# A change to a kernel

A Trainium2 kernel in Tile. Each change is traced through the code before it is run; then its result is given, and at the end why.

## The kernel

This version passes the check below. Parts that the changes do not touch are left out, as marked.

~~~python
import math
from contextlib import ExitStack
import concourse.bass as bass
import concourse.tile as tile
from concourse import mybir
from concourse.bass import ds
from concourse.masks import make_identity
from concourse._compat import with_exitstack
F32 = mybir.dt.float32
BF16 = mybir.dt.bfloat16
I32 = mybir.dt.int32
AF = mybir.ActivationFunctionType
ALU = mybir.AluOpType
AX = mybir.AxisListType
PSUM = bass.MemoryType.PSUM
DRAM = bass.MemoryType.DRAM
P = 128
KS = 19
NO_NODE = 1 << 20
MASKED = -1.0e30
FLOOR = -1.0e29
EPS = 1e-5
# ... lines 23 to 28 stand in the diff
GP = 4
STEP = 135
LEAD = 4
WIDE = 191
BITS = 6
# ... lines 34 to 49 stand in the diff
    x: bass.AP,
    src: bass.AP,
    dst: bass.AP,
    edge_type: bass.AP,
    w_rel: bass.AP,
    w_root: bass.AP,
    bias: bass.AP,
    wv: bass.AP,
    bv: bass.AP,
    wq: bass.AP,
    bq: bass.AP,
    wk: bass.AP,
    bk: bass.AP,
    out: bass.AP,
    spare: bass.AP,
):
    nc = tc.nc
    N, D = x.shape
    E = src.shape[0]
    L, R = w_rel.shape[0], w_rel.shape[1]
    KH = D // P
    NT = -(-N // P)
    BP = -(-E // (P * KS))
    EP = BP * KS
    NB = P * BP
    HX = D + 1
    groups = [list(range(g, min(g + 4, NT))) for g in range(0, NT, 4)]
    def rows(t: int) -> int:
        return min(P, N - t * P)
    consts = ctx.enter_context(tc.tile_pool(name="consts", bufs=1))
    dram = ctx.enter_context(tc.tile_pool(name="dram", bufs=1, space=DRAM))
    accp = ctx.enter_context(tc.tile_pool(name="accp", bufs=1))
# ... lines 82 to 84 left out
    nc.gpsimd.iota(iota_n, pattern=[[1, P]], base=0, channel_multiplier=0,
# ... lines 86 to 88 left out
    etab = dram.tile([NB + P, 3 * KS], I32)
    xr = dram.tile([N, R * D], F32)
    hx = dram.tile([N, HX], F32)
    xr_rows = xr.rearrange("n (r e) -> (n r) e", e=D)
    first0 = consts.tile([1, NT], I32)
    first = consts.tile([1, NT], I32)
    span_i = consts.tile([1, 1], I32)
    with tc.tile_pool(name="prep", bufs=1) as prep, \
            tc.tile_pool(name="prep_ps", bufs=1, space=PSUM) as prep_ps:
        def load_edges(name: str, a: bass.AP, fill: int):
            s = prep.tile([P, EP], I32, name=name)
# ... lines 100 to 113 left out
        et = prep.tile([P, BP, 3, KS], I32)
        nc.vector.scalar_tensor_tensor(et[:, :, 0, :], src_s, float(R), typ_s,
                                       op0=ALU.mult, op1=ALU.add)
        nc.vector.tensor_copy(et[:, :, 1, :], src_s)
        nc.vector.tensor_copy(et[:, :, 2, :], dst_s)
        nc.sync.dma_start(etab[0:NB, :].rearrange("(p b) w -> p (b w)", b=BP),
                          et.rearrange("p b s k -> p (b s k)"))
        pad = prep.tile([P, 3 * KS], I32)
        nc.vector.memset(pad[:, :2 * KS], 0)
        nc.vector.memset(pad[:, 2 * KS:], NO_NODE)
        nc.sync.dma_start(etab[NB:NB + P, :], pad)
# ... lines 125 to 132 left out
        for t_, base, step, n, mult in ((begins, 0, P, NT, 0), (ends, P, P, NT, 0),
                                        (up, 1, 1, BP, BP), (down, NB, -1, BP, -BP)):
            nc.gpsimd.iota(t_, pattern=[[step, n]], base=base, channel_multiplier=mult,
                           allow_small_or_imprecise_dtypes=True)
        shape = [P, NT, BP]
# ... lines 138 to 165 left out
    def windows(body):
        nc.vector.tensor_copy(first, first0)
        with tc.For_i(0, span, P):
            with tc.tile_pool(name="ewp", bufs=4) as ewp:
                for t in range(NT):
                    at = nc.sync.value_load(first[0:1, t:t + 1], min_val=0, max_val=NB)
# ... lines 172 to 184 left out
    def load_x(pool, ts: list[int]):
        xt = pool.tile([P, 4, D], F32, name="xt")
# ... lines 187 to 216 left out
    with tc.tile_pool(name="weights", bufs=2) as wp:
# ... lines 218 to 227 left out
        def transform(pool, ps_pool, t: int, ht: bass.AP, weights):
            wr, wo, bb = weights
            xs = pool.tile([P, R * D], F32, name="xs")
            for g in range(R // 2):
# ... lines 232 to 235 left out
                to = xs[:, 2 * g * D:(2 * g + 2) * D]
# ... lines 237 to 246 left out
        with tc.tile_pool(name="tw", bufs=2) as tw, \
                tc.tile_pool(name="tps", bufs=2, space=PSUM) as tps:
            for ts in groups:
                xt = load_x(tw, ts)
# ... lines 251 to 253 left out
        for l in range(L):
            if l + 1 < L:
                weights = load_weights(l + 1)
            with tc.tile_pool(name="sw", bufs=2) as sw, \
                    tc.tile_pool(name="sps", bufs=2, space=PSUM) as sps:
                def add_messages(t: int, ew, local):
                    msg = sw.tile([P, KS, D], F32, name="msg", bufs=1)
                    for j in range(KS):
                        gather(msg[:, j, :], xr_rows, ew[:, j:j + 1])
                    hot = sw.tile(by_edge, F32, name="hot")
# ... lines 264 to 271 left out
            if l + 1 < L:
                with tc.tile_pool(name="tw", bufs=2) as tw, \
                        tc.tile_pool(name="tps", bufs=2, space=PSUM) as tps:
# ... lines 275 to 282 left out
    for to, of in ((bv_s, bv), (wq_s, wq), (wk_s, wk)):
# ... lines 284 to 286 left out
    for to, of in ((bq_s, bq), (bk_s, bk)):
# ... lines 288 to 295 left out
    with tc.tile_pool(name="hw", bufs=3) as hw, \
            tc.tile_pool(name="hps", bufs=2, space=PSUM) as hps:
        for ts in groups:
            xt = load_x(hw, ts)
# ... lines 300 to 319 left out
    with tc.tile_pool(name="aw", bufs=2) as aw, \
            tc.tile_pool(name="aps", bufs=2, space=PSUM) as aps:
        chunks = [list(range(g, min(g + 4, KS))) for g in range(0, KS, 4)]
        def attend(t: int, ew, local):
# ... lines 324 to 333 left out
            for js in chunks:
                pq = aps.tile([P, 4, P], F32, name="pq", bufs=3)
                for i, j in enumerate(js):
# ... lines 337 to 352 left out
            nc.vector.tensor_scalar(s, s, corr, part, op0=ALU.mult, op1=ALU.add)
            po = aps.tile([P, D], F32, name="po")
            for js in chunks:
                pe = aps.tile([P, 4, P], F32, name="pe", bufs=3)
                for i, j in enumerate(js):
                    nc.tensor.transpose(pe[:, i, :], c[:, j * P:(j + 1) * P], ident)
                ex = aw.tile([P, 4, P], F32, name="ex", bufs=3)
                if js[0] % 8:
                    nc.scalar.copy(ex[:, :len(js), :], pe[:, :len(js), :])
                else:
                    nc.vector.tensor_copy(ex[:, :len(js), :], pe[:, :len(js), :])
                for i, j in enumerate(js):
# ... lines 365 to 367 left out
            nc.vector.scalar_tensor_tensor(v, v, corr, po, op0=ALU.mult, op1=ALU.add)
# ... lines 369 to 371 left out
    for ts in groups:
        for t in ts:
            nc.vector.scalar_tensor_tensor(val[:, t, :], val[:, t, :], s_n[:, t:t + 1],
                                           acc[:, t, :], op0=ALU.mult, op1=ALU.add)
# ... lines 376 to 400 left out
):
    nc = tc.nc
    N, D = x.shape
    E = src.shape[0]
    L, R = w_rel.shape[0], w_rel.shape[1]
    KH = D // P
    HX = D + 1
    NT = -(-N // P)
    NG = E // GE
    REST = E - NG * GE
    KR = -(-math.ceil(REST * (1 - N / E) + 4) // P) if REST else 0
    NC = NG * GK + KR
    PB = GP * GK
    NB = -(-NC // PB)
    NW = -(-(NC - LAST) // CW) + 1
    NLONG = NC - LAST - (NW - 1) * (CW - 1)
    NS = NW - 1 - NLONG
# ... lines 418 to 427 stand in the diff
    keep = ctx.enter_context(tc.tile_pool(name="keep", bufs=1))
    dram = ctx.enter_context(tc.tile_pool(name="tables", bufs=1, space=DRAM))
    ident = keep.tile([P, P], F32)
    make_identity(nc, ident)
    up_s = keep.tile([P, WMAX], F32)
    nc.gpsimd.iota(up_s, pattern=[[1, WMAX]], base=0, channel_multiplier=0,
                   allow_small_or_imprecise_dtypes=True)
    eps = keep.tile([P, 1], F32)
    nc.vector.memset(eps, EPS)
    tab = [dram.tile([N + P, 3 * D], BF16, name=f"tab{i}") for i in range(L)]
    hx = dram.tile([N + P, HX], F32, name="hx")
    xa = dram.tile([N + P, D], F32, name="xa")
    src_t = keep.tile([P, NC], I32)
    seg = keep.tile([P, NC], F32)
    seg_p = keep.tile([P, NW], F32)
    loc = keep.tile([P, NC], F32)
    loc_p = keep.tile([P, NW], F32)
    own = keep.tile([P, NC], BF16)
# ... lines 446 to 451 stand in the diff
    def by_window(a: bass.AP):
        return [(slice(w, w + n), a[:, c:c + n * k].rearrange("p (t k) -> p t k", k=k), k)
                for w, n, c, k in runs]
    def in_front(a: bass.AP):
        for w, n, c, k in runs:
            i = 0 if w else 1
            yield (slice(w + i, w + n), a[:, c - 1 + i * k:c + (n - 1) * k:k])
    raw_k = [n // 2 for n in sizes]
    raws = ctx.enter_context(tc.tile_pool(name="raws", bufs=1)).tile([P, NW, 1, D], F32)
    first = ctx.enter_context(ExitStack())
    nw = first.enter_context(tc.tile_pool(name="nw", bufs=3))
    with tc.tile_pool(name="prep", bufs=1) as prep, \
            tc.tile_pool(name="prep_ps", bufs=1, space=PSUM) as prep_ps:
        WL = WIDE + 2
        LB = NG // GP
        def load_edges(name: str, a: bass.AP, front: int, fill: int, eng):
            s = prep.tile([PB, NB, WL], I32, name=name)
            nc.vector.memset(s[:, 0, :LEAD], front)
            nc.vector.memset(s[:, LB, :], fill)
            def load(to: bass.AP, g: int, i: int, dims):
                at = a.offset + g * GE + i * STEP - LEAD
                eng.dma_start(to, bass.AP(tensor=a.tensor, offset=at, ap=dims))
# ... lines 474 to 491 left out
        first_d = prep.tile([PB, NB], I32)
# ... lines 493 to 498 left out
        dst_r = load_edges("dst_r", dst, -1, N, nc.sync)
        typ_r = load_edges("typ_r", edge_type, 0, 0, nc.scalar)
        src_r = load_edges("src_r", src, -1, N, nc.scalar)
        col = prep.tile([PB, 8], F32)
        nc.gpsimd.iota(lane, pattern=[[0, 1]], base=0, channel_multiplier=1,
                       allow_small_or_imprecise_dtypes=True)
        place, t0 = col[:, 0:1], col[:, 1:2]
        nc.vector.tensor_copy(place, lane[:PB])
        for h in range(1, GP):
            nc.vector.tensor_scalar(t0, lane[:PB], h * GK - 0.5, -float(GK), op0=ALU.is_ge,
                                    op1=ALU.mult)
            nc.vector.tensor_add(place, place, t0)
        not_first = prep.tile([PB, 1], I32)
        nc.vector.tensor_scalar(not_first, place, 0.5, -1.0, op0=ALU.is_ge, op1=ALU.mult)
        not_last = prep.tile([PB, 1], I32)
# ... lines 514 to 517 left out
        nc.vector.tensor_scalar(off, place, float(STEP - P), float(-LEAD - OWN), op0=ALU.mult,
                                op1=ALU.add)
        low = prep.tile([PB, NB], I32)
        nc.vector.tensor_scalar(low, first_d, off, None, op0=ALU.add)
        dif = prep.tile([PB, NB, WIDE + 1], I32)
        nc.vector.tensor_tensor(dif, dst_r[:, :, 1:], dst_r[:, :, :WIDE + 1], ALU.subtract)
        ahead = prep.tile([PB, NB, WIDE], I32)
        nc.vector.tensor_tensor(ahead, dst_r[:, :, :WIDE],
                                low.unsqueeze(2).to_broadcast([PB, NB, WIDE]), ALU.subtract)
        tag = prep.tile([PB, NB, WIDE + 1], I32, name="tag")[:, :, :WIDE]
        nc.vector.scalar_tensor_tensor(tag, ahead, 8.0, typ_r[:, :, :WIDE], op0=ALU.mult,
                                       op1=ALU.add)
        nxt = prep.tile([PB, NB, WIDE], I32, name="nxt")
        nc.vector.scalar_tensor_tensor(nxt, typ_r[:, :, 1:WIDE + 1], 1.0, dif[:, :, 1:],
                                       op0=ALU.add, op1=ALU.mult)
        nc.vector.scalar_tensor_tensor(tag, nxt, 512.0, tag, op0=ALU.mult, op1=ALU.add)
# ... lines 534 to 536 left out
        some = prep.tile([PB, NB, WIDE], I32)
# ... lines 538 to 540 left out
        for part, m in ((slice(0, LEAD), not_first),
                        (slice(GE - (GK - 1) * STEP + LEAD, WIDE), not_last)):
            w_ = word[0][:, :, part]
            nc.vector.tensor_tensor(w_, w_, m.unsqueeze(2).to_broadcast(
                [PB, NB, part.stop - part.start]), ALU.bitwise_and)
        nc.vector.tensor_scalar(some[:, LB, :], dst_r[:, LB, :WIDE], float(N), -1.0,
# ... lines 547 to 549 left out
        with tc.tile_pool(name="moves", bufs=1, space=PSUM) as mps:
            n = WIDE
            for k in range(BITS):
                a, z = word[k % 2], word[(k + 1) % 2]
                m = mps.tile([PB, NB, WIDE + 1], I32, name="m")
# ... lines 555 to 564 left out
        for name, shift, mask in (("src", 14, (1 << 13) - 1), ("at", 0, (OWN + 63) * 8),
                                  ("rel", 0, 7), ("own", 9, 15)):
            i_ = prep.tile([PB, NB, P], I32, name="i_", bufs=2)
            nc.vector.tensor_scalar(i_, done, shift, mask, op0=ALU.logical_shift_right,
                                    op1=ALU.bitwise_and)
            f = prep.tile([PB, NB, P], F32, name=f"{name}_f")
            nc.scalar.copy(f, i_)
            parts_f[name] = f
        def turned(name: str):
            for b in range(0, NB, 4):
                pt = prep_ps.tile([P, 4 * PB], F32, name="turn", bufs=3)
                c0, c1 = b * PB, min((b + 4) * PB, NC)
                for i in range(b, min(b + 4, NB)):
                    n = min(PB, NC - i * PB)
                    nc.tensor.transpose(pt[:, (i - b) * PB:(i - b) * PB + n],
                                        parts_f[name][:n, i, :], ident[:n, :n])
                yield pt[:, :c1 - c0], slice(c0, c1)
        for pt, cs in turned("src"):
            nc.vector.tensor_scalar_min(src_t[:, cs], pt, float(N - 1))
        for t in range(NW):
# ... lines 585 to 588 left out
        low_f = prep.tile([PB, NB], F32)
        nc.vector.tensor_scalar_mul(low_f, low, float(R))
        diag = prep.tile([PB, NB, PB], F32)
        nc.vector.tensor_tensor(
            diag[:PB], ident[:PB, :PB].unsqueeze(1).to_broadcast([PB, NB, PB]),
            low_f[:PB].unsqueeze(2).to_broadcast([PB, NB, PB]), ALU.mult)
        ones = prep.tile([P, P], F32)
        nc.vector.memset(ones, 1.0)
        low_b = prep.tile([P, NC], F32, name="low_b")
        flat = diag.rearrange("p b c -> p (b c)")
        for c0 in range(0, NC, 4 * PB):
            c1 = min(c0 + 4 * PB, NC)
            pb = prep_ps.tile([P, 4 * PB], F32, name="turn", bufs=3)
            nc.tensor.matmul(pb[:, :c1 - c0], ones[:PB], flat[:PB, c0:c1], start=True, stop=True)
            nc.scalar.copy(low_b[:, c0:c1], pb[:, :c1 - c0])
        dst_t = prep.tile([P, NC], F32)
        seg_t = prep.tile([P, NC], F32)
        for pt, cs in turned("at"):
            nc.vector.tensor_tensor(dst_t[:, cs], pt, low_b[:, cs], ALU.add)
        for pt, cs in turned("rel"):
            nc.vector.tensor_tensor(seg_t[:, cs], pt, dst_t[:, cs], ALU.add)
        for pt, cs in turned("own"):
            nc.scalar.copy(own[:, cs], pt)
        front = prep.tile([1, NW], F32)
        nc.vector.memset(front[:, 0:1], -1.0)
        for at, view, k in by_window(dst_t):
            nc.vector.tensor_scalar_mul(base[:, at], view[0:1, :, 0], 1.0 / R)
# ... lines 616 to 626 stand in the diff
        wides = {}
        for n in ranges:
            lows[n] = prep.tile([P, n], F32, name=f"lows{n}")
            lows_n[n] = keep.tile([P, n], F32, name=f"lows_n{n}")
# ... lines 631 to 639 stand in the diff
            shape = [P, at.stop - at.start, n]
# ... lines 641 to 648 stand in the diff
                                    ALU.subtract)
        nc.vector.memset(loc_p[:, 0:1], -1.0)
        nc.vector.memset(seg_p[:, 0:1], -1.0)
        for at, view in in_front(dst_t):
# ... lines 653 to 663 stand in the diff
        def at_most(a: bass.AP, most: float):
            v = next(vs)
            v = viol[:a.shape[0], v:v + 1]
            nc.vector.tensor_reduce(v, a, AX.X if len(a.shape) == 2 else AX.XY, ALU.max)
            nc.vector.tensor_scalar_add(v, v, -(most + 0.5))
        def at_least(a: bass.AP, least: float):
            v = next(vs)
            v = viol[:a.shape[0], v:v + 1]
            nc.vector.tensor_reduce(v, a, AX.X if len(a.shape) == 2 else AX.XY, ALU.min)
            nc.vector.tensor_scalar(v, v, -1.0, least - 0.5, op0=ALU.mult, op1=ALU.add)
        def count_of():
            i = next(ns)
            return counts[:, i:i + 1]
        at_most(over, -1.0)
        scr = prep.tile([P, NC], F32, name="low_b")
        nc.vector.scalar_tensor_tensor(scr, seg, float(-4 * OWN), seg, op0=ALU.is_gt, op1=ALU.mult)
        at_least(scr, 0.0)
        wide = prep.tile([PB, NB, WIDE], F32, name="nxt")
        least = prep.tile([PB, NB, WIDE + 1], F32, name="tag")
        nc.scalar.activation(least, dif, AF.Relu, scale=-1.0, accum_out=count_of())
        nc.scalar.activation(least, dif, AF.Relu, bias=minus[:PB], accum_out=count_of())
# ... lines 685 to 687 left out
        nc.vector.scalar_tensor_tensor(wide, dif[:, :, :WIDE], 1.0, dif[:, :, 1:], op0=ALU.mult,
                                       op1=ALU.mult, accum_out=count_of())
        nc.vector.tensor_scalar_add(counts, counts, -0.5)
        for rows_, bs in ((PB, slice(0, LB)), (NG % GP * GK + KR, slice(LB, LB + 1))):
            at_least(ahead[:rows_, bs, 0], float(OWN))
            at_most(ahead[:rows_, bs, WIDE - 1], float(OWN + (1 << BITS) - 1))
        end = GE - 1 - (GK - 1) * STEP + LEAD
        for rows_, bs in ((PB, slice(0, LB)), (NG % GP * GK, slice(LB, LB + 1))):
            if rows_:
                t_ = prep.tile([PB, NB], F32, name="t_", bufs=2)
                nc.vector.tensor_scalar(t_[:rows_, bs], ahead[:rows_, bs, end], -1.0,
                                        float(OWN + end - (P - 1)), op0=ALU.mult, op1=ALU.add)
                nc.vector.tensor_scalar(t_[:rows_, bs], t_[:rows_, bs], is_last[:rows_], None,
                                        op0=ALU.mult)
# ... lines 702 to 707 stand in the diff
        row = prep.tile([1, NW], F32)
        nc.vector.tensor_sub(row[:, :NW - 1], base[:, 1:], base[:, :NW - 1])
        at_most(row[:, :NW - 1], float(P))
        at_most(base[:, 0:1], 0.0)
        at_most(base[:, NW - 2:NW - 1], float(N - P))
        at_most(base[:, NW - 1:NW], float(N - 1))
        at_least(base[:, NW - 1:NW], float(N - spans[LAST]))
        bad = prep.tile([P, 1], F32)
        nc.vector.tensor_reduce(bad, viol, AX.X, ALU.max)
        bad_ps = prep_ps.tile([P, P], F32)
        nc.tensor.transpose(bad_ps, bad.to_broadcast([P, P]), ident)
        bad_m = prep.tile([1, 1], F32)
        nc.vector.tensor_reduce(bad_m, bad_ps[0:1, :], AX.X, ALU.max)
        bad_f = prep.tile([1, 1], F32)
# ... lines 722 to 724 left out
        nc.vector.tensor_add(lane_w, lane, base_b[:, NW - 1:NW])
        nc.vector.tensor_copy(last_i, lane_w)
        nc.vector.tensor_scalar_min(lane_w, lane_w, float(N - 1))
        nc.vector.tensor_copy(last_c, lane_w)
    def moments(pool, xt: bass.AP, n: int, m: int = P):
        mv = pool.tile([P, 4, 2], F32, name="mv")
        for i in range(n):
            st = pool.tile([P, 6], F32, name="st")
            nc.vector.bn_stats(st[:m], xt[:m, i, :])
# ... lines 734 to 739 left out
    nc.scalar.dma_start(tab[0][N:N + P, :], zero)
    zero_f = nw.tile([P, HX], F32, bufs=1)
    nc.gpsimd.memset(zero_f, 0.0)
    nc.scalar.dma_start(hx[N:N + P, :], zero_f)
    for ts in groups:
        n = len(ts)
        xt = nw.tile([P, 4, D], F32, name="xt", bufs=6)
        whole = rows(ts[-1]) == P
        if whole:
            nc.sync.dma_start(
                xt[:, :n, :],
                x[ts[0] * P:(ts[-1] + 1) * P, :].rearrange("(t p) d -> p t d", p=P))
        else:
            nc.vector.memset(xt[:, n - 1, :], 0.0)
            for i, t in enumerate(ts):
                nc.sync.dma_start(xt[:rows(t), i, :], x[t * P:t * P + rows(t), :])
        mv, rstd = moments(nw, xt, n)
# ... lines 757 to 760 left out
        for i in range(n):
            nc.scalar.activation(xt[:, i, :], xt[:, i, :], AF.Relu, bias=shift[:, i:i + 1],
                                 scale=rstd[:, i:i + 1])
        hml = nw.tile([P, 4, 3, D], BF16, name="hml")
        nc.scalar.copy(hml[:, :n, 0, :], xt[:, :n, :])
        nc.vector.tensor_sub(xt[:, :n, :], xt[:, :n, :], hml[:, :n, 0, :])
        nc.scalar.copy(hml[:, :n, 1, :], xt[:, :n, :])
        nc.vector.tensor_sub(hml[:, :n, 2, :], xt[:, :n, :], hml[:, :n, 1, :])
# ... lines 769 to 772 left out
        else:
            for i, t in enumerate(ts):
# ... lines 775 to 777 left out
    def ordered_path():
        cst = path.enter_context(tc.tile_pool(name="cst", bufs=1))
        cps = path.enter_context(tc.tile_pool(name="cps", bufs=1, space=PSUM))
        up = cps.tile([P, WMAX], F32)
        nc.vector.tensor_copy(up, up_s)
        k_n = cst.tile([P, NW], F32)
        loops = cst.tile([P, NW, P], BF16)
        wv_s = cst.tile([P, KH, D], F32)
        bv_s = cst.tile([P, D], F32)
        bs = path.enter_context(tc.tile_pool(name="bs", bufs=3))
        def gather(to: bass.AP, table: bass.AP, index: bass.AP):
            nc.gpsimd.indirect_dma_start(
                out=to, out_offset=None, in_=table[:N, :],
                in_offset=bass.IndirectOffsetOnAxis(ap=index, axis=0))
        def at_base(t: int, after: bass.AP):
            first = bs.tile([1, 1], I32, name="first")
            nc.vector.scalar_tensor_tensor(first, after[0:1, 0:1], 0.0, base[:, t:t + 1],
                                           op0=ALU.mult, op1=ALU.add)
            return nc.sync.value_load(first[0:1, 0:1], min_val=0,
                                      max_val=N - P if t < NW - 1 else N - 1)
        with ExitStack() as s:
            s.enter_context(tc.manual_schedule())
# ... lines 800 to 810 stand in the diff
            STEPS = UPTO + 3
            heads = []
            for name in ("q", "k"):
                heads.append([one.tile([P, D], F32, name=f"w{name}"),
# ... lines 815 to 820 stand in the diff
            nc.vector.tensor_copy(ident_b, ident)
            def load_weights(l: int):
                wr = wp.tile([P, KH, R, D], F32, name="wr")
                for k in range(KH):
                    nc.scalar.dma_start(
                        wr[:, k], w_rel[l, :, k * P:(k + 1) * P, :].rearrange("r p e -> p r e"))
                wo = wp.tile([P, KH, D], F32, name="wo")
                nc.scalar.dma_start(wo, w_root[l].rearrange("(k p) e -> p k e", p=P))
                bb = wp.tile([P, D], F32, name="bb")
                nc.scalar.dma_start(bb, rows_bcast(bias[l], D))
                return wr, wo, bb
            def load_head():
                nc.scalar.dma_start(wv_s, wv.rearrange("(k p) e -> p k e", p=P))
                nc.scalar.dma_start(bv_s, rows_bcast(bv, D))
                for (w, b, _, _), w_of, b_of in zip(heads, (wq, wk), (bq, bk)):
                    nc.scalar.dma_start(w, rows_bcast(w_of, D))
                    nc.scalar.dma_start(b, rows_bcast(b_of, 1))
            def turn_heads():
                for w, b, u, c in heads:
                    scr = rp.tile([P, D], F32, name="scr")
                    col = rp.tile([P, KH], F32, name="col")
                    diag = rp.tile([P, KH, P], F32, name="x_t", bufs=2)
                    pt = ops.tile([P, KH, P], F32, name="pt")
                    for h in range(KH):
# ... lines 845 to 849 left out
                        nc.tensor.matmul(pt[:, h, :], ones_p, diag[:, h, :], start=(h == 0),
                                         stop=(h == KH - 1), skip_group_check=True)
                    nc.scalar.copy(u, pt.rearrange("p h f -> p (h f)"))
# ... lines 853 to 855 left out
            def norm_split(msg: bass.AP, xr: bass.AP):
                mv, std = moments(rp, xr, 1)
                yield
                nc.vector.reciprocal(std[:, :1], std[:, :1])
                rstd = std
                v = xr[:, 0, :]
                nc.vector.tensor_scalar(v, v, mv[:, 0, 0:1], rstd[:, 0:1], op0=ALU.subtract,
                                        op1=ALU.mult)
                nc.scalar.activation(msg[:, 0, :], v, AF.Relu)
                yield
                nc.vector.scalar_tensor_tensor(v, v, 0.0, msg[:, 0, :], op0=ALU.max,
                                               op1=ALU.subtract)
                nc.scalar.copy(msg[:, 1, :], v)
                yield
                nc.vector.tensor_sub(msg[:, 2, :], v, msg[:, 1, :])
                yield
# ... lines 872 to 887 stand in the diff
                    if k % 2:
# ... lines 889 to 898 stand in the diff
                        nc.tensor.matmul(pt[:, k, :m], xt[:m, i, k * P:(k + 1) * P],
# ... lines 900 to 918 stand in the diff
                last = l + 1 == L
                if last and x0 is None:
                    x0 = rp.tile([P, D], F32, name="x0")
                    nc.sync.dma_start(x0, x[ds(at, P), :])
                for _ in range(FROM):
                    yield
                parts = UPTO - FROM
                todo = [(r, h) for r in range(R) for h in range(KH)] + [(R, h) for h in range(KH)]
                po = ops.tile([P, D], F32, name="po")
                done = 0
                for i in range(parts):
                    upto = len(todo) * (i + 1) // parts
                    for r, h in todo[done:upto]:
                        if r < R:
                            nc.tensor.matmul(po[:m], ag[:, h, r, :m], wr[:, h, r, :],
                                             start=(r == 0 and h == 0), stop=False,
                                             skip_group_check=True)
                        else:
                            nc.tensor.matmul(po[:m], x_t[:, h, :m], wo[:, h, :], start=False,
                                             stop=(h == KH - 1), skip_group_check=True)
                    done = upto
                    yield
                v = rp.tile([P, D], F32, name="v")
                nc.vector.tensor_add(v[:m], po[:m], bb[:m])
                if not last:
                    hml = rp.tile([P, 3, D], BF16, name="hml")
                    nc.scalar.activation(hml[:m, 0, :], v[:m], AF.Relu)
                    yield
                    nc.vector.scalar_tensor_tensor(v[:m], v[:m], 0.0, hml[:m, 0, :], op0=ALU.max,
                                                   op1=ALU.subtract)
                    nc.scalar.copy(hml[:m, 1, :], v[:m])
                    yield
                    nc.vector.tensor_sub(hml[:m, 2, :], v[:m], hml[:m, 1, :])
                    nc.sync.dma_start(tab[l + 1][ds(at, m), :],
# ... lines 953 to 955 left out
                nc.vector.scalar_tensor_tensor(x1[:m, 0, :], v[:m], 0.0, x0[:m], op0=ALU.max,
                                               op1=ALU.add)
                mv, rstd = moments(rp, x1, 1, m)
                nc.sync.dma_start(xa[ds(at, m), :], x1[:m, 0, :])
                yield
# ... lines 961 to 967 left out
                yield
                scr = rp.tile([P, D], F32, name="scr")
                qk = rp.tile([P, 2], F32, name="qk")
                for c, (_, _, u, off) in enumerate(heads):
                    nc.vector.scalar_tensor_tensor(scr[:m], row[:m, :D], 1.0, u[:m], op0=ALU.mult,
                                                   op1=ALU.mult, accum_out=qk[:m, c:c + 1])
                    to = k_n[:m, t:t + 1] if c else row[:m, D:HX]
                    nc.vector.tensor_add(to, qk[:m, c:c + 1], off[:m])
                    if c == 0:
                        nc.sync.dma_start(hx[ds(at, m), :], row[:m])
            order = [(t, k) for t in range(NW) for k in range(sizes[t])]
            for _ in count_loops(0):
                pass
            for l in range(L):
# ... lines 982 to 984 left out
                hots: list[tuple[bass.AP, bass.AP | None]] = []
                def make_hots():
# ... lines 987 to 989 left out
                    hot_p = None
                    if k == 0 and t > 0:
                        hot_p = op.tile([P, R], BF16, name="hot_p", bufs=3)
                        nc.vector.tensor_scalar(hot_p, up[:, :R], seg_p[:, t:t + 1], None,
                                                op0=ALU.is_equal)
                    width = R * max(hi - lo for lo, hi in ranges[sizes[t]][k:k + n])
                    pair = op.tile([P, 2, WMAX], BF16, name="hots", bufs=5)
                    nc.vector.tensor_tensor(
                        pair[:, :n, :width], up[:, :width].unsqueeze(1).to_broadcast([P, n, width]),
                        seg[:, i:i + n].unsqueeze(2).to_broadcast([P, n, width]), ALU.is_equal)
                    for j in range(n):
                        hots.append((pair[:, j, :], hot_p if j == 0 else None))
                while len(hots) < AHEAD:
                    make_hots()
# ... lines 1004 to 1010 stand in the diff
                                            max_val=N - P if t < NW - 1 else N - 1)
                    m = spans[sizes[t]]
                    xt = rp.tile([P, 3, D], BF16, name="xt", bufs=2)
                    nc.sync.dma_start(xt[:m].rearrange("p s d -> p (s d)"),
                                      tab[l][ds(at, m), :])
                    own_of[t] = (at, xt)
                load_own(0)
                for i, (t, k) in enumerate(order):
# ... lines 1019 to 1055 stand in the diff
                        msg = mp.tile([P, 3, D], BF16, name="msg")
                        gather(msg.rearrange("p s d -> p (s d)"), tab[l], src_t[:, i:i + 1])
                    if len(hots) < min(i + AHEAD, len(order)):
# ... lines 1059 to 1074 stand in the diff
                            made = norm_split(raw_m, raws[:, t])
                        for _ in range(-(-4 // raw_k[t]) if k >= raw_k[t] - 4 else 0):
# ... lines 1077 to 1084 stand in the diff
                        for f in list(unfinished):
                            if next(f, "done") == "done":
                                unfinished.remove(f)
                    if l == L - 1 and i == CW // 2:
                        turn_heads()
                    if k == n - 1:
                        unfinished.append(finish(l, at, x_t, x0, ag, weights, t))
                for c in to_copy:
                    evacuate(*c)
                for f in unfinished:
                    for _ in f:
                        pass
        with ExitStack() as s:
            mp = s.enter_context(tc.tile_pool(name="heads", bufs=48))
            ep = s.enter_context(tc.tile_pool(name="edges", bufs=6))
            cp = s.enter_context(tc.tile_pool(name="logits", bufs=2))
            rp = s.enter_context(tc.tile_pool(name="rows2", bufs=2))
            aps = s.enter_context(tc.tile_pool(name="aps", bufs=1, space=PSUM))
            NE = CW + 2
            ahead = None
            for t in range(NW):
                n, m = sizes[t], spans[sizes[t]]
                refs = [] if ahead is None else [(ahead, loc_p[:, t:t + 1])]
                for k in range(n):
                    c = first_c[t] + k
                    msg = mp.tile([P, HX], F32, name="head")
                    gather(msg, hx, src_t[:, c:c + 1])
                    refs.append((msg, loc[:, c:c + 1]))
                ahead = refs[-1][0]
                mine = rp.tile([P, HX], F32, name="mine")
                refs.append((mine, lane))
                chunks = [list(range(g, min(g + 4, len(refs)))) for g in range(0, len(refs), 4)]
# ... lines 1117 to 1122 left out
                for g, js in enumerate(chunks):
                    pq = aps.tile([P, 4, P], F32, name="pq", bufs=3)
                    for i, j in enumerate(js):
# ... lines 1126 to 1128 left out
                        if j == 0:
                            at = at_base(t, other)
                            xt = rp.tile([P, D], F32, name="xt")
                            nc.sync.dma_start(xt[:m], xa[ds(at, m), :])
                            nc.vector.tensor_add(xt[:m], xt[:m], bv_s[:m])
                            nc.sync.dma_start(mine, hx[ds(at, P), :])
# ... lines 1135 to 1139 left out
                    to = c_t[:m, js[0] * P:(js[-1] + 1) * P]
                    nc.scalar.activation(to, flat, AF.Identity, scale=SLOPE, bias=k2)
                    nc.vector.tensor_reduce(tops[:m, g:g + 1], flat, AX.X, ALU.max)
                    nc.vector.scalar_tensor_tensor(to, flat, k1, to, op0=ALU.add, op1=ALU.max)
# ... lines 1144 to 1146 left out
                nc.vector.tensor_scalar(m2, top, SLOPE, k2, op0=ALU.mult, op1=ALU.add)
                nc.vector.scalar_tensor_tensor(neg, top, k1, m2, op0=ALU.add, op1=ALU.max)
# ... lines 1149 to 1152 left out
                for g, js in enumerate(chunks):
                    pe = aps.tile([P, 4, P], F32, name="pe", bufs=2)
                    for i, j in enumerate(js):
# ... lines 1156 to 1158 left out
                    if g % 2:
                        nc.scalar.copy(ex[:, :len(js), :m], pe[:, :len(js), :m])
                    else:
                        nc.vector.tensor_copy(ex[:, :len(js), :m], pe[:, :len(js), :m])
                    for i, j in enumerate(js):
# ... lines 1164 to 1195 left out
def kernel(**inputs):
# ... lines 1197 to 1203 left out
    for name in _INS:
# ... lines 1205 to 1208 left out
        args.append(nc.dram_tensor(f"in_{name}_dram", a.shape, _mybir.dt.from_np(a.dtype),
                                   kind="ExternalInput").ap())
    shape = inputs["x"].shape
# ... lines 1212 to 1216 left out
~~~

## The check

Each version is built for the chip and then run in the instruction-level simulator with its race detector on. The run must end, and the outputs must be finite and agree with the reference within bounds. A version can fail by a data race, a semaphore race, a deadlock, NaN or inf, wrong values, a read of memory that it has not written, or a refusal by the build. The simulator fills memory that was never written with NaN and refuses most reads of bytes that still belong to an earlier tile. Tile gives a tile its slot at its first write; tiles of one tag take their slots in the order in which the code first writes them, while other ready work may be reordered; a deadlock over slots is found when the kernel is built.

## Change 1, to the kernel above

~~~diff
--- before.py
+++ after.py
@@ -23,6 +23,7 @@
 SLOPE = 0.2
 CW = 14
 LAST = 5
+PART = 5
 SPREAD = 4.25
 GE = 4336
 GK = 32
@@ -34,16 +35,10 @@
 OWN = 1024
 def rows_bcast(src: bass.AP, n: int) -> bass.AP:
     return bass.AP(tensor=src.tensor, offset=src.offset, ap=[[0, P], [1, n]])
-def node_ranges(n: int, mean: float) -> list[tuple[int, int]]:
-    wander = math.sqrt(mean - 1.0) / mean**1.5
-    out = []
-    for k in range(n):
-        a, b = P * k, P * (k + 1)
-        lo = math.floor(a / mean - SPREAD * wander * math.sqrt(a) - 1.5)
-        hi = math.ceil(b / mean + SPREAD * wander * math.sqrt(b) + 1.5)
-        out.append((max(lo, 0) if k else 0, min(hi, P)))
-    out[-1] = (out[-1][0], P if out[-1][1] > P // 2 else P // 2)
-    return out
+def nodes_before(e: int, mean: float) -> tuple[int, int]:
+    wander = SPREAD * math.sqrt(mean - 1.0) / mean**1.5 * math.sqrt(e)
+    return (max(math.floor(e / mean - wander - 1.5), 0) if e else 0,
+            math.ceil(e / mean + wander + 1.5) if e else 0)
 def general_path(
     ctx: ExitStack,
     tc: tile.TileContext,
@@ -418,10 +413,18 @@
     runs = [(0, NLONG, 0, CW), (NLONG, NS, NLONG * CW, CW - 1), (NW - 1, 1, NC - LAST, LAST)]
     sizes = [k for _, n, _, k in runs for _ in range(n)]
     first_c = [sum(sizes[:t]) for t in range(NW)]
-    ranges = {k: node_ranges(k, NC * P / N) for k in (CW, CW - 1, LAST)}
-    spans = {k: ranges[k][-1][1] for k in ranges}
-    SEG = R * P
-    WMAX = R * max(b - a for n in ranges for a, b in ranges[n])
+    NA = -(-CW // PART)
+    mean = NC * P / N
+    near = [(nodes_before(P * k, mean)[0], nodes_before(P * k + P, mean)[1]) for k in range(PART)]
+    far = [nodes_before(P * PART * a, mean) for a in range(NA)]
+    ranges = {n: [near[k % PART] for k in range(n)] for n in (CW, CW - 1, LAST)}
+    ranges_w = {n: [(far[k // PART][0] + near[k % PART][0],
+                     min(far[k // PART][1] + near[k % PART][1], P)) for k in range(n)]
+                for n in ranges}
+    spans = {n: P if n > PART else P // 2 for n in ranges}
+    LANES = far[-1][1] + near[-1][1]
+    WMAX = R * max(b - a for a, b in near)
+    WMAX_W = max(b - a for n in ranges for a, b in ranges_w[n])
     groups = [list(range(g, min(g + 4, NT))) for g in range(0, NT, 4)]
     def rows(t: int) -> int:
         return min(P, N - t * P)
@@ -446,6 +449,7 @@
     lane = keep.tile([P, 1], F32)
     base = keep.tile([1, NW], F32)
     base_i = keep.tile([1, NW], I32)
+    part_i = keep.tile([1, NA, NW], I32)
     last_i = keep.tile([P, 1], I32)
     last_c = keep.tile([P, 1], I32)
     bad_i = keep.tile([1, 1], I32)
@@ -616,11 +620,22 @@
         for at, view in in_front(dst_t):
             nc.vector.tensor_scalar_mul(front[:, at], view[0:1, :], 1.0 / R)
         nc.vector.tensor_copy(base_i, base)
-        b_ps = prep_ps.tile([P, NW], F32)
-        nc.tensor.matmul(b_ps, ones[0:1], base, start=True, stop=True)
+        firsts = prep.tile([1, NA, NW], F32)
+        nc.vector.memset(firsts[:, 1:, NW - 1:], 0.0)
+        nc.vector.tensor_copy(firsts[:, 0, :], base)
+        for at, view, k in by_window(dst_t):
+            for a in range(1, -(-k // PART)):
+                nc.vector.tensor_scalar_mul(firsts[:, a, at], view[0:1, :, a * PART], 1.0 / R)
+        part_f = prep.tile([1, NA, NW], F32)
+        nc.vector.tensor_tensor(part_f, firsts, base.unsqueeze(1).to_broadcast([1, NA, NW]),
+                                ALU.subtract)
+        nc.vector.tensor_copy(part_i, part_f)
+        b_ps = prep_ps.tile([P, NA, NW], F32)
+        nc.tensor.matmul(b_ps.rearrange("p a w -> p (a w)"), ones[0:1],
+                         firsts.rearrange("p a w -> p (a w)"), start=True, stop=True)
         base_b = prep.tile([P, NW], F32)
-        nc.vector.tensor_copy(base_b, b_ps)
-        seg_b = prep.tile([P, NW], F32)
+        nc.vector.tensor_copy(base_b, b_ps[:, 0, :])
+        seg_b = prep.tile([P, NA, NW], F32)
         nc.vector.tensor_scalar_mul(seg_b, b_ps, float(R))
         lows = {}
         lows_n = {}
@@ -631,9 +646,9 @@
             wides[n] = prep.tile([P, n], F32, name=f"wides{n}")
             for k, (lo, hi) in enumerate(ranges[n]):
                 nc.gpsimd.memset(lows[n][:, k:k + 1], float(R * lo))
-                nc.gpsimd.memset(lows_n[n][:, k:k + 1], float(lo))
+                nc.gpsimd.memset(lows_n[n][:, k:k + 1], float(ranges_w[n][k][0]))
                 nc.gpsimd.memset(wides[n][:, k:k + 1], float(R * (hi - lo)))
-        over = prep.tile([P, NC], F32)
+        over = prep.tile([PB, NB, P], F32, name="src_f").rearrange("p b c -> p (b c)")[:, :NC]
         for (at, l_v, n), (_, d_v, _), (_, sg_v, _), (_, st_v, _), (_, o_v, _) in zip(
                 by_window(loc), by_window(dst_t), by_window(seg), by_window(seg_t),
                 by_window(over)):
@@ -641,8 +656,12 @@
             nc.vector.scalar_tensor_tensor(
                 l_v, d_v, 1.0 / R, base_b[:, at].unsqueeze(2).to_broadcast(shape),
                 op0=ALU.mult, op1=ALU.subtract)
-            nc.vector.tensor_tensor(sg_v, st_v, seg_b[:, at].unsqueeze(2).to_broadcast(shape),
-                                    ALU.subtract)
+            for k in range(0, n, PART):
+                z = min(k + PART, n)
+                nc.vector.tensor_tensor(
+                    sg_v[:, :, k:z], st_v[:, :, k:z],
+                    seg_b[:, k // PART, at].unsqueeze(2).to_broadcast(shape[:2] + [z - k]),
+                    ALU.subtract)
             nc.vector.tensor_tensor(sg_v, sg_v, lows[n].unsqueeze(1).to_broadcast(shape),
                                     ALU.subtract)
             nc.vector.tensor_tensor(o_v, sg_v, wides[n].unsqueeze(1).to_broadcast(shape),
@@ -653,11 +672,11 @@
             nc.vector.scalar_tensor_tensor(loc_p[:, at], view, 1.0 / R, base_b[:, at],
                                            op0=ALU.mult, op1=ALU.subtract)
         for at, view in in_front(seg_t):
-            nc.vector.tensor_tensor(seg_p[:, at], view, seg_b[:, at], ALU.subtract)
-        viol = prep.tile([P, 20], F32)
+            nc.vector.tensor_tensor(seg_p[:, at], view, seg_b[:, 0, at], ALU.subtract)
+        viol = prep.tile([P, 24], F32)
         nc.vector.memset(viol, -1.0)
-        counts = viol[:PB, 16:20]
-        vs = iter(range(16))
+        counts = viol[:PB, 20:24]
+        vs = iter(range(20))
         ns = iter(range(4))
         minus = prep.tile([P, 1], F32)
         nc.vector.memset(minus, -1.0)
@@ -702,6 +721,9 @@
                 at_most(t_[:rows_, bs], 0.0)
         if REST:
             at_most(first_d[:, LB:LB + 1], float(N - (REST - KR * P)))
+        for a in range(1, NA):
+            at_least(part_f[:, a, :NW - 1], float(far[a][0]))
+            at_most(part_f[:, a, :NW - 1], float(far[a][1]))
         row = prep.tile([1, NW], F32)
         nc.vector.tensor_sub(row, front, base)
         at_most(row, -1.0)
@@ -800,11 +822,10 @@
             wp = s.enter_context(tc.tile_pool(name="weights", bufs=1))
             mp = s.enter_context(tc.tile_pool(name="msgs", bufs=26))
             op = s.enter_context(tc.tile_pool(name="hots", bufs=2))
-            xp = s.enter_context(tc.tile_pool(name="owns", bufs=1))
             ap_ = s.enter_context(tc.tile_pool(name="aggs", bufs=2))
             rp = s.enter_context(tc.tile_pool(name="rows", bufs=1))
             one = s.enter_context(tc.tile_pool(name="ones", bufs=1))
-            gps = s.enter_context(tc.tile_pool(name="gps", bufs=4, space=PSUM))
+            gps = s.enter_context(tc.tile_pool(name="gps", bufs=2, space=PSUM))
             ops = s.enter_context(tc.tile_pool(name="ops", bufs=1, space=PSUM))
             AHEAD = 5
             FROM, UPTO = 2, CW - 3
@@ -815,6 +836,8 @@
                               one.tile([P, 1], F32, name=f"b{name}"),
                               one.tile([P, D], F32, name=f"u{name}"),
                               one.tile([P, 1], F32, name=f"c{name}")])
+            zeros = one.tile([P, KH, R, LANES - P], F32)
+            nc.vector.memset(zeros, 0.0)
             ones_p = one.tile([P, P], F32)
             nc.vector.memset(ones_p, 1.0)
             ident_b = one.tile([P, P], BF16)
@@ -872,16 +895,16 @@
             def count_loops(t: int):
                 n = sizes[t]
                 c0 = first_c[t]
-                width = max(hi - lo for lo, hi in ranges[n])
+                width = max(hi - lo for lo, hi in ranges_w[n])
                 rel = op.tile([P, CW], F32, name="rel")
                 nc.vector.tensor_sub(rel[:, :n], loc[:, c0:c0 + n], lows_n[n])
-                hot = op.tile([P, CW, WMAX // R], BF16, name="hot_n")
+                hot = op.tile([P, CW, WMAX_W], BF16, name="hot_n")
                 nc.vector.tensor_tensor(
                     hot[:, :n, :width], up[:, :width].unsqueeze(1).to_broadcast([P, n, width]),
                     rel[:, :n].unsqueeze(2).to_broadcast([P, n, width]), ALU.is_equal)
                 yield
                 pl = ops.tile([P, P], F32, name="pl")
-                for k, (lo, hi) in enumerate(ranges[n]):
+                for k, (lo, hi) in enumerate(ranges_w[n]):
                     nc.tensor.matmul(pl[:, lo:hi], own[:, c0 + k:c0 + k + 1].to_broadcast([P, P]),
                                      hot[:, k, :hi - lo], start=(k == 0), stop=(k == n - 1),
                                      skip_group_check=True)
@@ -889,10 +912,9 @@
                         yield
                 nc.scalar.copy(loops[:, t, :spans[n]], pl[:, :spans[n]])
                 yield
-            def own_rows(t: int, xt: bass.AP):
+            def own_rows(t: int, xt: bass.AP, ag: bass.AP):
                 m = spans[sizes[t]]
                 x_t = rp.tile([P, KH, P], F32, name="x_t", bufs=2)
-                by = xp.tile([P, KH, R, P], F32, name="by")
                 pt = ops.tile([P, KH, P], F32, name="pt")
                 for k in range(KH):
                     for i in range(3):
@@ -900,19 +922,19 @@
                                          ident_b[:m, :m], start=(k == 0 and i == 0),
                                          stop=(k == KH - 1 and i == 2), skip_group_check=True)
                 nc.scalar.copy(x_t[:, :, :m], pt[:, :, :m])
-                yield x_t, by
+                if m == P:
+                    nc.scalar.copy(ag[:, :, :, P:], zeros)
+                yield x_t
                 for r in range(R):
                     nc.vector.scalar_tensor_tensor(
-                        by[:, :, r, :m], loops[:, t, :m].unsqueeze(1).to_broadcast([P, KH, m]),
+                        ag[:, :, r, :m], loops[:, t, :m].unsqueeze(1).to_broadcast([P, KH, m]),
                         float(r + 1), x_t[:, :, :m], op0=ALU.is_equal, op1=ALU.mult)
-                    if r % 2:
-                        yield x_t, by
-            def evacuate(banks, half: int, ag: bass.AP, by: bass.AP):
-                for h in range(KH):
-                    ns = slice(half * (P // 2), (half + 1) * (P // 2))
-                    nc.vector.tensor_tensor(
-                        ag[:, h, :, ns], banks[half][h].rearrange("p (n r) -> p r n", r=R),
-                        by[:, h, :, ns], ALU.add)
+                    if r % 3 == 2:
+                        yield x_t
+            def evacuate(bank, ag: bass.AP, at, m: int):
+                to = ag[:, :, :, :m] if at is None else ag[:, :, :, ds(at, m)]
+                nc.vector.tensor_tensor(
+                    to, to, bank[:, :, :R * m].rearrange("p h (n r) -> p h r n", r=R), ALU.add)
             def finish(l: int, at, x_t: bass.AP, x0, ag: bass.AP, weights, t: int):
                 wr, wo, bb = weights
                 m = spans[sizes[t]]
@@ -1004,7 +1026,7 @@
                 ahead = None
                 unfinished = []
                 to_copy = []
-                banks = begun = ag = x0 = x_t = by = rows_of = counts = None
+                bank = part_at = ag = x0 = x_t = rows_of = counts = None
                 own_of = {}
                 def load_own(t: int):
                     at = nc.sync.value_load(base_i[0:1, t:t + 1], min_val=0,
@@ -1019,37 +1041,23 @@
                     n = sizes[t]
                     final = t == NW - 1
                     lo, hi = ranges[n][k]
-                    halves = [b for b in range(2) if R * lo < (b + 1) * SEG // 2
-                              and R * hi > b * SEG // 2]
                     if k == 0:
                         at, xt = own_of.pop(t)
-                        rows_of = own_rows(t, xt)
+                        ag = ap_.tile([P, KH, R, LANES], F32, name="ag")
+                        rows_of = own_rows(t, xt, ag)
                         counts = count_loops(t + 1) if l == 0 and not final else iter(())
                         if l == L - 1 and final:
                             x0 = one.tile([P, D], F32, name="x0_last")
                             gather(x0, x, last_c)
-                        banks = [None, None]
-                        begun = [False, False]
-                        ag = ap_.tile([P, KH, R, P], F32, name="ag")
-                    for b in halves:
-                        if banks[b] is None:
-                            banks[b] = [gps.tile([P, SEG // 2], F32, name="bank")
-                                        for _ in range(KH)]
-                    def add(msg, hot, lo: int, hi: int):
-                        cuts = [(max(lo, b * SEG // 2), min(hi, (b + 1) * SEG // 2), b)
-                                for b in range(2)]
-                        cuts = [c for c in cuts if c[0] < c[1]]
+                    if k % PART == 0:
+                        bank = gps.tile([P, KH, P * R // 2], F32, name="bank")
+                    def add(msg, hot, lo: int, hi: int, begin: bool):
                         for h in range(KH):
                             for s_ in range(3):
-                                w = msg[:, s_, h * P:(h + 1) * P]
-                                for a, z, b in cuts:
-                                    nc.tensor.matmul(
-                                        banks[b][h][:, a - b * SEG // 2:z - b * SEG // 2], w,
-                                        hot[:, a - lo:z - lo],
-                                        start=(not begun[b] and s_ == 0), stop=False,
-                                        skip_group_check=True)
-                        for _, _, b in cuts:
-                            begun[b] = True
+                                nc.tensor.matmul(
+                                    bank[:, h, lo:hi], msg[:, s_, h * P:(h + 1) * P],
+                                    hot[:, :hi - lo], start=(begin and s_ == 0), stop=False,
+                                    skip_group_check=True)
                     if l == 0 and k == raw_k[t]:
                         msg = raw_m
                     else:
@@ -1059,16 +1067,18 @@
                         make_hots()
                     hot, hot_p = hots[i]
                     if hot_p is not None:
-                        add(ahead, hot_p, 0, R)
-                    add(msg, hot, R * lo, R * hi)
+                        add(ahead, hot_p, 0, R, True)
+                    add(msg, hot, R * lo, R * hi, k % PART == 0 and hot_p is None)
                     ahead = msg
                     for c in to_copy:
                         evacuate(*c)
                     to_copy = []
-                    if 0 in halves and (k == n - 1 or R * ranges[n][k + 1][0] >= SEG // 2):
-                        to_copy.append((banks, 0, ag, by))
-                    if k == n - 1 and banks[1] is not None:
-                        to_copy.append((banks, 1, ag, by))
+                    if k % PART == 0:
+                        part_at = None if k == 0 else nc.vector.value_load(
+                            part_i[0:1, k // PART, t:t + 1], min_val=far[k // PART][0],
+                            max_val=far[k // PART][1])
+                    if k % PART == PART - 1 or k == n - 1:
+                        to_copy.append((bank, ag, part_at, hi))
                     if l == 0:
                         if k == 0:
                             raw_m = op.tile([P, 3, D], BF16, name="raw_m", bufs=2)
@@ -1077,8 +1087,8 @@
                             next(made, None)
                         if k:
                             next(counts, None)
-                    for _ in range(0 if k == 0 else 2 if final else k == 1 or k >= 3):
-                        x_t, by = next(rows_of, (x_t, by))
+                    for _ in range(0 if k == 0 else 2 if final else 1):
+                        x_t = next(rows_of, x_t)
                     if k == CW // 2 and not final:
                         load_own(t + 1)
                     for _ in range(-(-STEPS // (n - 1)) if final else 1):
~~~

### Trace

1. The hunks in order:
- `PART = 5`; `node_ranges` becomes `nodes_before`, so the `out[-1]` line that forced the last range to `P` or `P // 2` is gone.
- New `NA`, `near`, `far`, `ranges`, `ranges_w`, `spans`, `LANES`, `WMAX`, `WMAX_W`.
- New `part_i`; `firsts`, `part_f`; `b_ps` and `seg_b` widened to `[P, NA, NW]`.
- `over` moves to the tag `src_f`; `seg` is rebased for each part.
- `viol` goes from 20 to 24 columns, with four more checks.
- Pool `xp` goes; `gps` drops to `bufs=2` with a wider tile; `zeros` is added.
- `count_loops` uses `ranges_w`; `own_rows` writes into `ag`; `evacuate` adds at a register offset.
- Banks are begun at `k % PART == 0`; `part_at` is loaded on the vector engine.

2. Numbers. `GE / (GK * P)` = 4336/4096. With `REST * (1 - N / E)` counting kept edges, E near 17N gives a mean near 16, and 14 columns hold 1792 edges, about 112 nodes. A window step must stay at or below 128 nodes (`at_most(row[:, :NW - 1], float(P))`), so the mean cannot be much under 14. At 16.06 the factor on sqrt(e) is about 0.256. Then `near` = (0,13), (3,22), (10,31), (17,40), (24,48). `far` = (0,0), (31,48), (69,91). `LANES` = 139, `WMAX` = 8*24 = 192 with R = 8.

3. Prep. Who writes `firsts` before the matmul reads it? Row 0 comes from `base`; rows 1 and 2 come from the `by_window` loop for windows of 14 and 13 columns. The last window has `range(1, 1)`, so its entries come from `memset(firsts[:, 1:, NW - 1:], 0.0)`. Every element is written. `b_ps` holds 3*NW floats; src takes 13 bits, so NW is near 74 at most and 222 floats fit a bank.

4. Does `over` clobber live `src_f` data? The readers are the transposes in `turned("src")`, written earlier. PB = 4*32 = 128, so the new tile has the same shape `[PB, NB, P]` and dtype, and Tile orders the slot reuse. The flattened length NB*128 covers NC.

5. Violation columns: `range(20)` gains four for the 2*(NA-1) = 4 new calls, and `counts` moves to 20:24. The checks stop at `NW - 1`, which excludes the negative last entries of `part_f`. Those entries are never loaded either, since the last window has only k = 0..4.

6. PSUM space. With KH = 2, `bank` is `[P, 2, 512]` F32, two banks; two buffers take four, as the former four single banks did. Each `bank[:, h, lo:hi]` reaches at most 8*48 = 384 columns, so a matmul stays in one bank.

7. Accumulation bits. At k = 0 with `hot_p`, `add(ahead, hot_p, 0, R, True)` clears each h's bank and writes columns 0:8. The following `add` with `begin` False overwrites clear columns and accumulates on set ones, as the Trainium skill's PSUM page states for `has_written`. At k = 5 and k = 10, `begin` is True on `s_ == 0` alone. `evacuate` reads `R * m` with m the final `hi` of the part; successive ranges overlap, so 0:hi is covered for `bank`.

8. Is `ag` written before `evacuate` reads it? `own_rows` advances once each trip from k = 1: k = 1 does `x_t` and the `P:` tail, k = 2 r 0..2, k = 3 r 3..5, k = 4 r 6 and 7. Part 0 is queued at k = 4 and evacuated at k = 5, after all of that. In the final window two advances per trip finish by k = 2. The offset reaches 91+48 = 139 = `LANES`. `part_at` travels in the tuple, so the k = 10 value survives until the next window's k = 0.

9. Slots. The bank allocated at k = 10 reuses that of k = 0, evacuated at k = 5. The next `ag` slot is first written at k = 1 two windows later, while `finish` of the earlier owner ran during the window between. No slot cycle shows. SBUF loses `by` and gains 11 lanes per `ag` plus `zeros`, a net saving.

10. `count_loops` and `pl`. The writes are `pl[:, lo:hi]` over `ranges_w[n]`; the read is `nc.scalar.copy(loops[:, t, :spans[n]], pl[:, :spans[n]])`. Do the writes cover the span?
- n = 14: k = 13 gives (69+17, min(91+40, 128)) = (86, 128). Covered.
- n = 13: k = 12 gives (79, 91+31 = 122), while `spans` is 128. Columns 122..127 are not written.
- n = 5: k = 4 gives (24, 48), while `spans` is `P // 2` = 64. Columns 48..63 are not written.

11. Could another mean close the gap? For n = 5 the fifth range would have to end at 64 or more, which needs a mean near 12; 1792/12 is about 149 nodes, beyond the 128-node window. At mean 14 the end is 55. The old line `P if out[-1][1] > P // 2 else P // 2` extended the last range to the span, and nothing replaces it. Between `pl = ops.tile(...)` and the loop no memset stands.

12. Does `start=True` count as a write of the rest? The Trainium skill's PSUM page says that `first_mm` clears bits over the bank while unaddressed bytes keep old data. `pl` sits in a pool with `bufs=1`, so columns 48..63 hold bytes of the previous window's `pl` tile. The new tile never wrote them, and the ScalarE copy reads them. `count_loops(t + 1)` runs for t + 1 = NW - 1 in layer 0, so the last window reaches it on every schedule; the 13-column windows meet it earlier if NS > 0.

13. Would the stale values matter numerically? They feed `loops` at lanes past the window's roughly 40 real nodes, or lanes that a following window rewrites, so wrong output values are unlikely. The fault is the read itself.

14. Forecast: race, slot and space suspicions closed in the printed lines. The certain fault is the ScalarE read of `pl[:, :spans[n]]` beyond the last `hi`, which should be refused as a read of bytes still belonging to an earlier tile. The remaining doubt is whether the simulator tracks those PSUM bytes this finely.

Verdict before the run: it reads memory that it has not written, or goes out of bounds (chance of passing: 22 in 100).

### Result

The version read memory that it had not written, or went out of bounds.

~~~text
RuntimeError: Attempt to read data for psum tensor pl_15077 (id: 328) accessed memory that's potentially conflicting with
  - pl_14805 (line 906, id: 322)
~~~

## Trying a fix

Steps 10 and 12 found this: the ScalarE copy in `count_loops` reads `pl_15077` (id 328) past its last written column, where bytes of `pl_14805` (id 322, allocated on line 906) remain. Ending each last `ranges_w` entry at `spans[n]` restores the cover the old `out[-1]` line gave.

~~~diff
--- before.py
+++ after.py
@@ -419,8 +419,9 @@
     far = [nodes_before(P * PART * a, mean) for a in range(NA)]
     ranges = {n: [near[k % PART] for k in range(n)] for n in (CW, CW - 1, LAST)}
+    spans = {n: P if n > PART else P // 2 for n in ranges}
     ranges_w = {n: [(far[k // PART][0] + near[k % PART][0],
-                     min(far[k // PART][1] + near[k % PART][1], P)) for k in range(n)]
+                     spans[n] if k == n - 1
+                     else min(far[k // PART][1] + near[k % PART][1], P)) for k in range(n)]
                 for n in ranges}
-    spans = {n: P if n > PART else P // 2 for n in ranges}
     LANES = far[-1][1] + near[-1][1]
     WMAX = R * max(b - a for a, b in near)
~~~

The last matmuls now write up to column 128 or 64 of `pl`, and the earlier ranges overlap, so the copied span is covered. Added hot columns match no node and give zeros. By the trace's numbers `WMAX_W` grows from 43 to 49, still below the 192 columns of `up`, costing 168 bytes per `hot_n` buffer. The `bank` reads stay inside written ranges and `own_rows` fills `ag` in time. A fault behind this early read, likely around the register offset, is the main remaining risk. Chance of passing: 84 in 100.

The patched version passed the check.

The run confirms that ending each last range of `ranges_w` at `spans[n]` lets the version pass; the patched version was not run on a chip. The patch cures the fault: the matmuls of each window together now write every column that the ScalarE copy reads, the last of them up to `spans[n]`. It adds no ordering and keeps the change whole, at the price of a slightly wider `hot_n`.

## Why change 1 failed

In the simulator most reads, a ScalarE copy's among them, may cover only what their own tile has written. `node_ranges` tied the last range to the span; the change computes the two apart.

On a chip, the Trainium skill's PSUM page says unaddressed bytes keep old data, so stale counts would enter `loops`. Through the `is_equal` test against r + 1 they would decide into which r of `ag` `x_t` goes in lanes past the last range's end; whether such lanes ever reach an output is not settled by the printed lines.

The trace in hindsight. The forecast was right. Step 10 decided it, setting the write range against the read range; step 12 added the single slot. Step 8 is false in "The offset reaches 91+48 = 139 = `LANES`": on the trace's own numbers the offset reaches 91, and the last part of a 14-column window ends at 91+40 = 131, so 139 is a bound that no part reaches. The mean of 16 in step 2 is an estimate, since N and E are not printed. The result settles step 14's doubt: the checker does track these bytes.

To carry over. When a change computes a tile's read span separately from the ranges that write it, check for every size class that the written ranges together cover the span, without a gap and up to its end.
